# A change to a kernel

A Trainium2 kernel in Tile for eight cores. Each change is traced through the code before it is run; then its result is given, and at the end why.

## The inputs

From the reference program:

~~~python
kernel_name = 'mk_early_fusion_d1_tok_img1024_r4_550f61'
~~~

The reference program's inputs, by name, type and shape, before any split over the cores:

~~~text
x: bfloat16 [16, 3, 256, 256]
txt: bfloat16 [16, 128, 256]
L0_tok_scharr: bfloat16 [2, 1, 3, 3]
L0_attn_qkv_w: bfloat16 [768, 256]
L0_attn_qkv_b: bfloat16 [768]
L0_attn_proj_w: bfloat16 [256, 256]
L0_attn_proj_b: bfloat16 [256]
L0_ffn_gate_w: bfloat16 [8, 256]
L0_ffn_gate_b: bfloat16 [8]
L0_ffn_w1: bfloat16 [8, 256, 352]
L0_ffn_b1: bfloat16 [8, 352]
L0_ffn_w3: bfloat16 [8, 256, 352]
L0_ffn_b3: bfloat16 [8, 352]
L0_ffn_w2: bfloat16 [8, 352, 256]
L0_ffn_b2: bfloat16 [8, 256]
L0_ffn_sw1: bfloat16 [256, 352]
L0_ffn_sb1: bfloat16 [352]
L0_ffn_sw3: bfloat16 [256, 352]
L0_ffn_sb3: bfloat16 [352]
L0_ffn_sw2: bfloat16 [352, 256]
L0_ffn_sb2: bfloat16 [256]
~~~

## The kernel

This version passes the check below.

~~~python
import math
import numpy as np
import ml_dtypes
import concourse.bass as bass
from concourse import mybir
from concourse.replica_groups import get_cc_xor_peer_info
from concourse.dve_ops import TENSOR_TENSOR_REDUCE
BF = mybir.dt.bfloat16
F32 = mybir.dt.float32
FR = mybir.dt.float32r
F16 = mybir.dt.float16
I32 = mybir.dt.int32
U16 = mybir.dt.uint16
U32 = mybir.dt.uint32
AF = mybir.ActivationFunctionType
OP = mybir.AluOpType
AX = mybir.AxisListType
SHARD = ("core_a", "core_b", "hbm")
E, D, H, HEADS = 8, 256, 352, 16
HT = [(0, 128), (128, 128), (224, 128)]
CAP = 384
SCHEDULE = """
t0 t1 t0 wa f0 t1 f0 f0 f1 f0 f1 f0 f0 f1 wb f0 f1 f0 f0 f1 f0 f1 f0 f1 f0 f1 f1 f0
e0 f1 e0 e0 f1 e0 e0 f1 f1 e0 e0 e0 e0 e0 e1 e0 e1 e1 e1 e1 e1 e1 e1 e1 e1 e1
"""
PITCH = 392
ROUND16 = 1.5 * 2.0 ** 27
SLOPES = [(2.0 ** -0.5) ** k for k in range(1, 17)]
GRAY = (0.2989, 0.587, 0.114)
def input_shard_spec():
    return {"x": (SHARD, None, None, None), "txt": (SHARD, None, None)}
def _consts():
    bf = ml_dtypes.bfloat16
    p = np.arange(128)
    ident = np.eye(128, dtype=np.float32)
    eu = (p[None, :] == p[:, None] + 1).astype(np.float32)
    el = (p[None, :] == p[:, None] - 1).astype(np.float32)
    par = (p // 16) % 2
    before = (p[:, None] < p[None, :]).astype(np.float32)
    cb = np.concatenate([ident, eu, el, before, np.ones((128, 128))], axis=1).astype(bf)
    ch = np.concatenate([np.tile(p % 16, (128, 1)), np.tile(16 * np.arange(192), (128, 1))], axis=1).astype(np.float16)
    c = np.arange(192)
    rel = (p[:, None] - c[None, :]).astype(np.float32)
    ok = (rel <= 0) & (rel > -64)
    alibi = np.stack([np.where(ok, 4.0 * sl * rel, -1e30) for sl in SLOPES], axis=1).astype(bf)
    masks = np.stack([1.0 - par, par], axis=1).astype(np.float32)
    low = (p[:, None] % 16 == p[None, :] % 16).astype(np.float32)
    high = 1.0 * (p[:, None] // 16 == np.arange(8)[None, :])
    tok = (p[:, None] + 128 * np.arange(3)[None, :])
    base = np.tile(CAP * np.arange(8), (128, 1))
    iota8 = np.tile(np.arange(8), (128, 1))
    cf = np.concatenate([masks, ident, low, high, tok, base, iota8], axis=1).astype(np.float32)
    return cb, cf, ch, alibi.reshape(128, -1)
def kernel(tc, ins, outs):
    nc = tc.nc
    out = outs[0]
    cb_np, cf_np, ch_np, al_np = _consts()
    al_d = nc.inline_tensor(al_np, name="al")
    ch_d = nc.inline_tensor(ch_np, name="ch")
    cb_d = nc.inline_tensor(cb_np, name="cb")
    cf_d = nc.inline_tensor(cf_np, name="cf")
    with (
        tc.sbuf_pool(name="const", bufs=1) as cp,
        tc.sbuf_pool(name="work", bufs=2) as wp,
        tc.psum_pool(name="ps", bufs=6) as pp,
        tc.psum_pool(name="acc", bufs=1) as ap_,
    ):
        def ps(dtype=F32, cols=512):
            return pp.tile([128, cols], dtype, name="ps", tag="ps")
        half = cp.tile([128, 3], F32, name="half")
        nc.gpsimd.memset(half[:], -0.5)
        nc.scalar.preload_act_table_set("natural_log_exp_and_others")
        sc = cp.tile([128, 18], BF, name="sc")
        nc.scalar.dma_start(sc[:], ins["L0_tok_scharr"][:, :, :, :].rearrange("a b c d -> (a b c d)").partition_broadcast(128))
        cb = cp.tile([128, cb_np.shape[1]], BF, name="cbt")
        nc.scalar.dma_start(cb[:], cb_d[:, :])
        tokb = wp.tile([128, 7680], BF, name="tokb", tag="P1", bufs=1)
        xin = tokb[:, 0:3072].rearrange("p (b c n) -> p b c n", b=2, c=3)
        mats = tokb[:, 3072:7680].bitcast(FR).rearrange("p (a b n) -> p a b n", a=3, b=6)
        for b in range(2):
            nc.sync.dma_start(xin[:, b], ins["x"][b].rearrange("c (p t) w -> p c (t w)", t=2))
        cfull = cp.tile([128, cf_np.shape[1]], F32, name="cft")
        nc.scalar.dma_start(cfull[:], cf_d[:, :])
        ch = cp.tile([128, 320], F16, name="cht")
        nc.scalar.dma_start(ch[:], ch_d[:, :])
        txt = cp.tile([128, 2, 256], BF, name="txt")
        nc.sync.dma_start(txt[:], ins["txt"][:, :, :].rearrange("b p d -> p b d"))
        qkvw = cp.tile([128, 6, 256], BF, name="qkvw")
        nc.sync.dma_start(qkvw[:], ins["L0_attn_qkv_w"][:, :].rearrange("(o p) d -> p o d", p=128))
        W = cp.tile([128, HEADS, 192], BF, name="W")
        nc.sync.dma_start(W[:].rearrange("p h n -> p (h n)"), al_d[:, :])
        qkvb = cp.tile([6, 128], BF, name="qkvb")
        nc.sync.dma_start(qkvb[:], ins["L0_attn_qkv_b"][:].rearrange("(o p) -> o p", p=128))
        bvb = cp.tile([128, 256], BF, name="bvb")
        nc.sync.dma_start(bvb[:], ins["L0_attn_qkv_b"][512:768].partition_broadcast(128))
        projw = cp.tile([128, 2, 256], BF, name="projw")
        nc.sync.dma_start(projw[:], ins["L0_attn_proj_w"][:, :].rearrange("(o p) d -> p o d", p=128))
        pbb = cp.tile([128, 256], BF, name="pbb")
        nc.sync.dma_start(pbb[:], ins["L0_attn_proj_b"][:].partition_broadcast(128))
        gatew = cp.tile([8, 256], BF, name="gatew")
        nc.sync.dma_start(gatew[:], ins["L0_ffn_gate_w"][:, :])
        gbb = cp.tile([128, 8], BF, name="gbb")
        nc.sync.dma_start(gbb[:], ins["L0_ffn_gate_b"][:].partition_broadcast(128))
        bias = cp.tile([18, 352], BF, name="bias")
        nc.sync.dma_start(bias[0:8], ins["L0_ffn_b1"][:, :])
        nc.sync.dma_start(bias[8:16], ins["L0_ffn_b3"][:, :])
        nc.sync.dma_start(bias[16:17], ins["L0_ffn_sb1"][:].unsqueeze(0))
        nc.sync.dma_start(bias[17:18], ins["L0_ffn_sb3"][:].unsqueeze(0))
        b2a = cp.tile([9, 256], BF, name="b2a")
        nc.sync.dma_start(b2a[0:8], ins["L0_ffn_b2"][:, :])
        nc.sync.dma_start(b2a[8:9], ins["L0_ffn_sb2"][:].unsqueeze(0))
        w1 = cp.tile([128, 9, 2, 352], BF, name="w1")
        w3 = cp.tile([128, 9, 2, 352], BF, name="w3")
        w2 = cp.tile([128, 9, 3, 256], BF, name="w2")
        nc.sync.dma_start(w1[:, 8], ins["L0_ffn_sw1"][:, :].rearrange("(c p) h -> p c h", p=128))
        nc.sync.dma_start(w3[:, 8], ins["L0_ffn_sw3"][:, :].rearrange("(c p) h -> p c h", p=128))
        nc.sync.dma_start(w2[:, 8, 0:2], ins["L0_ffn_sw2"][0:256, :].rearrange("(c p) d -> p c d", p=128))
        nc.gpsimd.memset(w2[0:32, :, 2], 0.0)
        nc.sync.dma_start(w2[32:128, 8, 2], ins["L0_ffn_sw2"][256:352, :])
        for e0 in range(0, 8, 2):
            nc.sync.dma_start(w1[:, e0:e0 + 2], ins["L0_ffn_w1"][e0:e0 + 2].rearrange("e (c p) h -> p e c h", p=128))
            nc.sync.dma_start(w3[:, e0:e0 + 2], ins["L0_ffn_w3"][e0:e0 + 2].rearrange("e (c p) h -> p e c h", p=128))
            for e in (e0, e0 + 1):
                nc.sync.dma_start(w2[:, e, 0:2], ins["L0_ffn_w2"][e, 0:256].rearrange("(c p) d -> p c d", p=128))
            nc.sync.dma_start(w2[32:128, e0:e0 + 2, 2], ins["L0_ffn_w2"][e0:e0 + 2, 256:352].rearrange("e p d -> p e d"))
        ident, eu, el = cb[:, 0:128], cb[:, 128:256], cb[:, 256:384]
        before, ones = cb[:, 384:512], cb[:, 512:640]
        iota16, iotahi = ch[:, 0:128], ch[:, 128:320]
        cf = cfull[:]
        low, high, tok = cf[:, 130:258], cf[:, 258:266], cf[:, 266:269]
        base8, iota8 = cf[:, 269:277], cf[:, 277:285]
        msk, identf = cf[:, 0:2], cf[:, 2:130]
        s3 = cp.tile([128, 2, 3, 3], BF, name="s3")
        nc.vector.tensor_scalar(s3[:].rearrange("p a b c -> p (a b c)"), sc[:], 0.5, None, OP.mult)
        tmpm = wp.tile([128, 2, 6, 128], F32, name="tmpm", tag="P0", bufs=1)
        def bm(eng, dst, m, i):
            eng.tensor_tensor(
                dst.rearrange("p (a b) m -> p a b m", a=2),
                m.unsqueeze(1).unsqueeze(1).broadcast_to([128, 2, 3, 128]),
                s3[:, :, i, :].unsqueeze(3).broadcast_to([128, 2, 3, 128]),
                OP.mult)
        bm(nc.vector, mats[:, 0], ident, 1)
        bm(nc.vector, mats[:, 1], ident, 2)
        bm(nc.gpsimd, tmpm[:, 0], eu, 0)
        bm(nc.vector, mats[:, 2], ident, 0)
        bm(nc.gpsimd, tmpm[:, 1], el, 2)
        nc.vector.tensor_tensor(mats[:, 1], mats[:, 1], tmpm[:, 0], OP.add)
        nc.vector.tensor_tensor(mats[:, 2], mats[:, 2], tmpm[:, 1], OP.add)
        wT = cp.tile([128, 2, 768], BF, name="wT")
        pT = cp.tile([128, 2, 256], BF, name="pT")
        gT = cp.tile([128, 2, 8], FR, name="gT")
        qb = cp.tile([128, 6], F32, name="qb")
        bT = cp.tile([128, 3, 18], F32, name="bT")
        gray = cp.tile([128, 2, 2, 258], FR, name="gray")
        nc.gpsimd.memset(gray[:, :, :, 0:1].bitcast(F32), 0.0)
        nc.gpsimd.memset(gray[:, :, :, 257:258].bitcast(F32), 0.0)
        hres = cp.tile([128, 2, 3, 256], F32, name="hres")
        def tokenize(b):
            g0 = wp.tile([128, 512], F32, name="g0", bufs=1)
            nc.scalar.mul(g0[:], xin[:, b, 0], GRAY[0])
            g1 = wp.tile([128, 512], F32, name="g1", bufs=1)
            nc.vector.scalar_tensor_tensor(g1[:], xin[:, b, 1], GRAY[1], g0[:], OP.mult, OP.add)
            nc.vector.scalar_tensor_tensor(
                gray[:, b, :, 1:257], xin[:, b, 2].rearrange("p (t w) -> p t w", t=2), GRAY[2],
                g1[:].rearrange("p (t w) -> p t w", t=2), OP.mult, OP.add)
            yield
            for po in range(2):
                cv = ps()
                first = True
                for c in range(2):
                    for pi in range(2):
                        kind = 0 if pi == po else (1 if po == 0 else 2)
                        for dj in range(3):
                            nc.tensor.matmul(cv[:, c * 256:(c + 1) * 256], mats[:, kind, c * 3 + dj],
                                             gray[:, b, pi, dj:dj + 256], start=first,
                                             stop=(pi == 1 and dj == 2), skip_group_check=True)
                            first = False
                nc.vector.tensor_reduce(hres[:, b, po], cv[:].rearrange("p (c w) -> p w c", c=2), AX.X, OP.add,
                                        apply_absolute_value=True)
            nc.gpsimd.tensor_copy(hres[:, b, 2], txt[:, b])
        def layernorm(src, dst, tag):
            st = wp.tile([128, 3, 6], F32, name="st" + tag, tag="st")
            mv = wp.tile([128, 3, 2], F32, name="mv" + tag, tag="mv")
            for t_ in range(3):
                nc.vector.bn_stats(st[:, t_], src[:, t_])
                nc.vector.bn_aggr(mv[:, t_], st[:, t_])
            rs = wp.tile([128, 3], F32, name="rs" + tag, tag="rs")
            nc.gpsimd.tensor_scalar(rs[:], mv[:, :, 1], 1e-5, None, OP.add)
            nc.gpsimd.tensor_tensor(rs[:], rs[:], half[:], OP.pow)
            for t_ in range(3):
                nc.vector.tensor_scalar(dst[:, t_], src[:, t_], mv[:, t_, 0:1], rs[:, t_:t_ + 1], OP.subtract, OP.mult)
        h2 = cp.tile([128, 2, 3, 256], F32, name="h2")
        xn2T = cp.tile([128, 2, 384, 2], BF, name="xn2T")
        rwT = cp.tile([9, 2, 384], BF, name="rwT")
        nc.vector.memset(rwT[:], 1.0)
        rwk = cp.tile([128, 2, 2, 3], F32, name="rwk")
        idxA = cp.tile([128, 2, 192], U16, name="idxA")
        idxB = cp.tile([128, 2, 48], U16, name="idxB")
        cnt = cp.tile([1, 2, 8], I32, name="cnt")
        last_exp = None
        probs = [None, None]
        def front(b):
            nonlocal last_exp
            xn = wp.tile([128, 3, 256], BF, name="xn")
            layernorm(hres[:, b], xn, "a")
            hpb = hres[:, b]
            nc.gpsimd.tensor_tensor(hpb, hres[:, b], pbb[:].unsqueeze(1).broadcast_to([128, 3, 256]), OP.add)
            xnT = wp.tile([128, 2, 384], BF, name="xnT")
            for c in range(2):
                t = ps(BF, 1024)
                for k in range(3):
                    nc.tensor.transpose(t[:, k * 128:(k + 1) * 128], xn[:, k, c * 128:(c + 1) * 128], ident)
                nc.vector.tensor_copy(xnT[:, c, 0:256].rearrange("p (m o) -> p o m", o=2),
                                      t[:, 0:256].rearrange("p (o m) -> p o m", o=2))
                nc.scalar.copy(xnT[:, c, 256:384], t[:, 256:384])
            yield
            qT = wp.tile([128, 2, 384], BF, name="qT")
            kEO = wp.tile([128, 2, 2, 384], BF, name="kEO")
            va = wp.tile([128, 3, 16, 17], BF, name="va")
            for o in range(4):
                t = ps()
                for c in range(2):
                    nc.tensor.matmul(t[:, 0:384], wT[:, c, o * 128:(o + 1) * 128], xnT[:, c], start=(c == 0), stop=(c == 1))
                if o < 2:
                    nc.scalar.activation(qT[:, o], t[:, 0:384], AF.Identity, bias=qb[:, o:o + 1])
                else:
                    for e in range(2):
                        nc.vector.tensor_scalar(kEO[:, e, o - 2], t[:, 0:384], qb[:, o:o + 1], msk[:, e:e + 1], OP.add, OP.mult)
            nc.gpsimd.memset(va[:, :, :, 16:17], 1.0)
            for k in range(3):
                t = ps()
                for c in range(2):
                    nc.tensor.matmul(t[:, 0:256], xnT[:, c, k * 128:(k + 1) * 128], wT[:, c, 512:768], start=(c == 0), stop=(c == 1))
                nc.vector.tensor_tensor(va[:, k, :, 0:16], t[:, 0:256].rearrange("p (h d) -> p h d", h=16),
                                        bvb[:].rearrange("p (h d) -> p h d", h=16), OP.add)
            P = wp.tile([128, 16, 512], BF, name="P", tag="P%d" % b, bufs=1)
            probs[b] = P
            KT = [(0, 0, 192), (128, 192, 192), (256, 384, 128)]
            for e in range(2):
                for ct in range(2):
                    yield
                    ts = [ps() for g in range(4)]
                    for g in range(4):
                        h = ct * 8 + 2 * g + e
                        nc.tensor.matmul(ts[g][:, 0:384].rearrange("p (a n) -> p a n", a=2), ident,
                                         W[:, h].unsqueeze(1).broadcast_to([128, 2, 192]), start=True, stop=False, skip_group_check=True)
                        nc.tensor.matmul(ts[g][:, 384:512], ident, W[:, h, 0:128], start=False, stop=False, skip_group_check=True)
                    for k0, col, n in KT:
                        for g in range(4):
                            r = slice(32 * g, 32 * g + 32)
                            nc.tensor.matmul(ts[g][:, col:col + n], kEO[r, e, ct, k0:k0 + 128], qT[r, ct, k0:k0 + n],
                                             start=False, stop=(col == 384), skip_group_check=True)
                    for g in range(4):
                        h = ct * 8 + 2 * g + e
                        last_exp = nc.scalar.activation(P[:, h], ts[g][:], AF.Exp, scale=0.25)
            yield
            O = wp.tile([128, 6, 128], BF, name="O")
            ov = [ap_.tile([128, 512], F32, name="ov%d" % i, tag=("accA", "accB")[i]) for i in range(2)]
            def head_out(k, h, rows):
                bank = k if k < 2 else h // 8
                col = (h if k < 2 else 16 + h % 8) * 17
                return ov[bank][0:rows, col:col + 17]
            for k in range(3):
                for h in range(16):
                    nc.tensor.matmul(head_out(k, h, 128), P[:, h, KT[k][1]:KT[k][1] + 128], va[:, k, h],
                                     start=(h == 0 and k < 2), stop=(k == 0), skip_group_check=True)
            for k in range(1, 3):
                for h in range(16):
                    c0 = KT[k - 1][1] + 128
                    nc.tensor.matmul(head_out(k, h, 64), P[:, h, c0:c0 + 64], va[:, k - 1, h],
                                     start=False, stop=True, skip_group_check=True)
            rc = wp.tile([128, 2, 24], F32, name="rc")
            for i in range(2):
                o3 = ov[i][:, 0:408].rearrange("p (h d) -> p h d", h=24)
                nc.vector.reciprocal(rc[:, i], o3[:, :, 16])
                nc.vector.tensor_tensor(O[:, 3 * i:3 * i + 3].rearrange("p c (h d) -> p (c h) d", d=16), o3[:, :, 0:16],
                                        rc[:, i].unsqueeze(2).broadcast_to([128, 24, 16]), OP.mult)
            yield
            guard(b, rc, O, qT, kEO, va)
            yield
            OT = wp.tile([128, 2, 384], BF, name="OT")
            for c in range(2):
                t = ps(BF, 1024)
                for k in range(3):
                    nc.tensor.transpose(t[:, k * 128:(k + 1) * 128], O[:, ((0, 1), (3, 4), (2, 5))[k][c]], ident)
                nc.vector.tensor_copy(OT[:, c], t[:, 0:384])
            for k in range(3):
                t = ps()
                for c in range(2):
                    lt = OT[:, c, 256:384] if k == 2 else OT[:, c, 0:256].rearrange("p (m o) -> p o m", o=2)[:, k]
                    nc.tensor.matmul(t[:, 0:256], lt, pT[:, c], start=(c == 0), stop=(c == 1))
                nc.vector.tensor_tensor(h2[:, b, k], t[:, 0:256], hpb[:, k], OP.add)
            yield
            xn2 = wp.tile([128, 3, 256], F32, name="xn2", bufs=1)
            xn2R = wp.tile([128, 2, 384], FR, name="xn2R", bufs=1)
            layernorm(h2[:, b], xn2, "b")
            for c in range(2):
                t = ps()
                for k in range(3):
                    nc.tensor.transpose(t[:, k * 128:(k + 1) * 128], xn2[:, k, c * 128:(c + 1) * 128], identf)
                nc.vector.tensor_copy(xn2R[:, c], t[:, 0:384])
                nc.scalar.copy(xn2T[:, b, :, c], t[:, 0:384])
            yield
            t = ps()
            for k in range(3):
                for c in range(2):
                    nc.tensor.matmul(t[:, k * 8:k * 8 + 8], xn2R[:, c, k * 128:(k + 1) * 128], gT[:, c],
                                     start=(k == 0 and c == 0), stop=(c == 1), skip_group_check=True)
            lg = t[:, 0:24].rearrange("p (k e) -> p k e", k=3)
            mx = wp.tile([128, 3], F32, name="mx")
            nc.vector.tensor_reduce(mx[:], lg, AX.X, OP.max)
            sb = wp.tile([128, 3, 8], F32, name="sb")
            nc.vector.tensor_tensor(sb[:], lg, mx[:].unsqueeze(2).broadcast_to([128, 3, 8]), OP.subtract)
            nc.scalar.activation(sb[:], sb[:], AF.Exp)
            sm = wp.tile([128, 3], F32, name="sm")
            nc.vector.tensor_reduce(sm[:], sb[:], AX.X, OP.add)
            nc.vector.reciprocal(sm[:], sm[:])
            nc.vector.tensor_tensor(sb[:], sb[:], sm[:].unsqueeze(2).broadcast_to([128, 3, 8]), OP.mult)
            bi = wp.tile([128, 3, 8], F32, name="bi")
            nc.vector.tensor_tensor(bi[:], sb[:], gbb[:].unsqueeze(1).broadcast_to([128, 3, 8]), OP.add)
            m8 = wp.tile([128, 3, 8], F32, name="m8")
            for k in range(3):
                nc.vector.max(m8[:, k], bi[:, k])
            mi = wp.tile([128, 3, 8], U32, name="mi")
            for k in range(3):
                nc.vector.max_index(mi[:, k], m8[:, k], bi[:, k])
            mf = wp.tile([128, 3, 2], F32, name="mf")
            nc.vector.tensor_copy(mf[:], mi[:, :, 0:2])
            oh = wp.tile([128, 2, 3, 8], F32, name="oh")
            nc.vector.tensor_tensor(oh[:], iota8.unsqueeze(1).unsqueeze(1).broadcast_to([128, 2, 3, 8]),
                                    mf[:].rearrange("p t k -> p k t").unsqueeze(3).broadcast_to([128, 2, 3, 8]), OP.is_equal)
            m = wp.tile([128, 3, 8], BF, name="m")
            nc.vector.tensor_tensor(m[:], oh[:, 0], oh[:, 1], OP.add)
            t = ps()
            for k in range(3):
                nc.tensor.matmul(t[:, k * 8:k * 8 + 8], before, m[:, k], start=(k == 0), stop=(k == 0), skip_group_check=True)
                for kk in range(k):
                    nc.tensor.matmul(t[:, k * 8:k * 8 + 8], ones, m[:, kk], start=False, stop=(kk == k - 1), skip_group_check=True)
            for k in range(3):
                nc.tensor.matmul(t[0:1, 24:32], ones[:, 0:1], m[:, k], start=False, stop=(k == 2), skip_group_check=True)
            nc.vector.tensor_scalar(cnt[:, b], t[0:1, 24:32], 1.0, None, OP.max)
            sl8 = wp.tile([128, 3, 8], F32, name="sl8")
            nc.vector.tensor_tensor(sl8[:], t[:, 0:24].rearrange("p (k e) -> p k e", k=3), base8.unsqueeze(1).broadcast_to([128, 3, 8]), OP.add)
            slw = wp.tile([128, 2, 3, 8], F32, name="slw")
            nc.vector.tensor_tensor(slw[:], oh[:], sl8[:].unsqueeze(1).broadcast_to([128, 2, 3, 8]), OP.mult)
            slot = wp.tile([128, 6], F32, name="slot")
            nc.vector.tensor_reduce(slot[:], slw[:].rearrange("p k t e -> p (k t) e"), AX.X, OP.add)
            lo = wp.tile([128, 6], F32, name="lo")
            yield
            hi = wp.tile([128, 6], F32, name="hi")
            nc.vector.tensor_scalar(hi[:], slot[:], -7.5, ROUND16, OP.add, OP.add)
            nc.vector.tensor_scalar(hi[:], hi[:], -ROUND16, None, OP.add)
            nc.vector.tensor_tensor(lo[:], slot[:], hi[:], OP.subtract)
            L = wp.tile([128, 6, 128], F16, name="L", tag="g0", bufs=1)
            R = wp.tile([128, 6, 192], F16, name="R", tag="xn2", bufs=1)
            for q in range(6):
                (nc.gpsimd if q > 3 else nc.vector).tensor_scalar(L[:, q], iota16, lo[:, q:q + 1], None, OP.is_equal)
                nc.vector.tensor_scalar(R[:, q], iotahi, hi[:, q:q + 1], tok[:, q % 3:q % 3 + 1], OP.is_equal, OP.mult)
            yield
            t = ps()
            for q in range(6):
                nc.tensor.matmul(t[:, 0:192], L[:, q], R[:, q], start=(q == 0), stop=(q == 5))
            nc.vector.tensor_copy(idxA[:, b], t[:, 0:192])
            dB = wp.tile([128, 6, 8], F32, name="dB")
            nc.vector.tensor_tensor(dB[:], high.unsqueeze(1).broadcast_to([128, 6, 8]), slot[:].unsqueeze(2).broadcast_to([128, 6, 8]), OP.mult)
            t = ps()
            nc.tensor.matmul(t[:, 0:48], low, dB[:].rearrange("p q n -> p (q n)"), start=True, stop=True)
            nc.scalar.copy(idxB[:, b], t[:, 0:48])
            rwo = wp.tile([128, 2, 3, 8], F32, name="rwo")
            nc.vector.tensor_tensor(rwo[:], oh[:], sb[:].unsqueeze(1).broadcast_to([128, 2, 3, 8]), OP.mult)
            nc.vector.tensor_reduce(rwk[:, b].rearrange("p k t -> p (k t)"), rwo[:].rearrange("p k t e -> p (k t) e"), AX.X, OP.add)
            rw = wp.tile([128, 3, 8], BF, name="rw")
            nc.vector.tensor_tensor(rw[:], rwo[:, 0], rwo[:, 1], OP.add)
            t = ps(BF, 1024)
            for k in range(3):
                nc.tensor.transpose(t[0:8, k * 128:(k + 1) * 128], rw[:, k], ident)
            nc.vector.tensor_copy(rwT[0:8, b], t[0:8, 0:384])
        def guard(b, rc, O, qT, kEO, va):
            pass
        def weights_a():
            for c in range(2):
                t = ps(BF, 1024)
                for o in range(6):
                    nc.tensor.transpose(t[:, o * 128:(o + 1) * 128], qkvw[:, o, c * 128:(c + 1) * 128], ident)
                nc.scalar.copy(wT[:, c], t[:, 0:768])
            t = ps(BF, 1024)
            nc.tensor.transpose(t[:, 16:22], qkvb[:, :], ident[0:6, 0:6])
            nc.vector.tensor_copy(qb[:], t[:, 16:22])
        def weights_b():
            t = ps(BF, 1024)
            for c in range(2):
                for o in range(2):
                    nc.tensor.transpose(t[:, c * 256 + o * 128:c * 256 + (o + 1) * 128], projw[:, o, c * 128:(c + 1) * 128], ident)
            nc.scalar.copy(pT[:].rearrange("p c o -> p (c o)"), t[:, 0:512])
            t = ps(BF, 1024)
            for c in range(2):
                nc.tensor.transpose(t[:, c * 8:(c + 1) * 8], gatew[:, c * 128:(c + 1) * 128], ident[0:8, 0:8])
            for j, (o, n) in enumerate(HT):
                nc.tensor.transpose(t[0:n, 32 + 18 * j:50 + 18 * j], bias[:, o:o + n], ident[0:18, 0:18])
            nc.vector.tensor_copy(gT[:].rearrange("p c e -> p (c e)"), t[:, 0:16])
            nc.vector.tensor_copy(bT[:].rearrange("p c e -> p (c e)"), t[:, 32:86])
        def once(f):
            f()
            yield
        wa, wb = once(weights_a), once(weights_b)
        def step(g, n=1):
            for _ in range(n):
                next(g, None)
        every = cp.tile([128, 8, 2, 768], BF, name="every")
        mine = cp.tile([128, 2, 768], BF, name="mine")
        outv = out[:, :, :].rearrange("(r b) n d -> b r n d", b=2)
        def send(cc, b, sem):
            total = sum(bin(get_cc_xor_peer_info(q, q).peer_dma_mask).count("1") for q in range(8))
            for arm in tc.SwitchCoreId([mybir.EngineType.Pool, mybir.EngineType.SP], n=128):
                r = arm.logical % 8
                peer = get_cc_xor_peer_info(arm.logical, r)
                cc.remote_dma(every[:, r, b], mine[:, b], remote_sem=cc.sems[sem], pid=peer.peer_pid,
                              routing_id=peer.peer_routing_id, dma_engine_mask=peer.peer_dma_mask)
                if r == 0:
                    cc.wait_inc(cc.sems[sem], total, acquire=[every[:, :, b]])
                    nc.sync.dma_start(outv[b][:, 0:256].rearrange("r (p t) d -> p r (t d)", t=2), every[:, :, b, 0:512])
                    nc.sync.dma_start(outv[b][:, 256:384].rearrange("r p d -> p r d"), every[:, :, b, 512:768])
        first_silu = True
        with tc.collective(replica_groups=[list(range(8))], shared_outs=[every[:]], sems=2) as cc:
            regs = {}
            for eng, nm in ((nc.tensor, "pe"), (nc.scalar, "act"), (nc.vector, "dve")):
                regs[nm] = [eng.alloc_register("cnt_%s%d" % (nm, i)) for i in range(8)]
            def ffn(b):
                nonlocal first_silu
                accA = ap_.tile([128, 512], F32, name="accA", tag="accA")
                accB = ap_.tile([128, 512], F32, name="accB", tag="accB")
                acc = [accA[:, 0:256], accA[:, 256:512], accB[:, 0:256]]
                for k in range(3):
                    nc.tensor.matmul(acc[k], rwT[:, b, k * 128:(k + 1) * 128], b2a[:], start=(k != 1), stop=False, skip_group_check=True)
                for j, (o, n) in enumerate(HT):
                    A1, A3 = ps(), ps()
                    for A, w in ((A3, w3), (A1, w1)):
                        for c in range(2):
                            nc.tensor.matmul(A[:, 0:384], w[:, 8, c, o:o + n], xn2T[:, b, :, c], start=(c == 0), stop=(c == 1))
                    u3 = wp.tile([128, 384], BF, name="u3s", bufs=2)
                    nc.scalar.activation(u3[:], A3[:, 0:384], AF.Identity, bias=bT[:, j, 17:18])
                    u = wp.tile([128, 384], BF, name="us", bufs=2)
                    nc.vector.scalar_tensor_tensor(u[:], A1[:, 0:384], bT[:, j, 16:17], u3[:], OP.add, OP.mult)
                    s = wp.tile([128, 384], BF, name="ss", bufs=3)
                    si = nc.scalar.activation(s[:], u[:], AF.Silu)
                    if first_silu:
                        first_silu = False
                        tc.add_manual_dep(si.ins, last_exp.ins.name, mybir.DependencyInfo(mybir.DependencyClass.NoSync, mybir.DependencyReason.DATA), reason="table order")
                    for k in range(3):
                        nc.tensor.matmul(acc[k], s[:, k * 128:(k + 1) * 128], w2[:, 8, j], start=False, stop=(j == 2), skip_group_check=True)
                for k in range(3):
                    nc.vector.tensor_tensor(h2[:, b, k], acc[k], h2[:, b, k], OP.add)
                yield
                shp = {}
                for eng, nm, pats in ((nc.tensor, "pe", (1, 2)), (nc.scalar, "act", (1, 2, 3)), (nc.vector, "dve", (1, 2, 3))):
                    rg = regs[nm]
                    eng.reg_load(rg, cnt[0:1, b])
                    vals = [eng.snap(r, min_val=1, max_val=CAP) for r in rg]
                    for pi, pat in enumerate(pats):
                        sh = [eng.shape_register(8 * pi + i) for i in range(8)]
                        for i in (0, 4):
                            eng.move_shape(sh[i:i + 4], [[(PITCH, 3), (1, v)] if pat == 3 else [(pat, v)] for v in vals[i:i + 4]])
                        shp[nm, pat] = sh
                oeT = probs[b][:].rearrange("p h n -> p (h n)")[:, 0:8 * CAP * 2].rearrange("p (e n c) -> p e n c", e=8, c=2)
                def up(e):
                    xg = wp.tile([128, CAP, 2], BF, name="xg", bufs=8)
                    nc.gpsimd.indirect_copy(xg[:].rearrange("p n c -> p (n c)").bitcast(F32), xn2T[:, b].rearrange("p n c -> p (n c)").bitcast(F32), idxA[:, b, e * 24:(e + 1) * 24], True)
                    pe1, pe2 = shp["pe", 1][e], shp["pe", 2][e]
                    ac1, ac2, ac3 = shp["act", 1][e], shp["act", 2][e], shp["act", 3][e]
                    dv1, dv2, dv3 = shp["dve", 1][e], shp["dve", 2][e], shp["dve", 3][e]
                    u1 = wp.tile([128, 3, PITCH], BF, name="u1", bufs=2)
                    u3 = wp.tile([128, 3, PITCH], BF, name="u3", bufs=2)
                    for j, (o, n) in enumerate(HT):
                        A1, A3 = ps(), ps()
                        for A, w in ((A3, w3), (A1, w1)):
                            for c in range(2):
                                nc.tensor.matmul(A[:, 0:CAP].shape_from_register(pe1), w[:, e, c, o:o + n],
                                                 xg[:, :, c].shape_from_register(pe2), start=(c == 0), stop=(c == 1))
                        nc.scalar.activation(u3[:, j, 0:CAP].shape_from_register(ac1), A3[:, 0:CAP].shape_from_register(ac1), AF.Identity,
                                             bias=bT[:, j, 8 + e:9 + e])
                        nc.vector.tensor_scalar(u1[:, j, 0:CAP].shape_from_register(dv1), A1[:, 0:CAP].shape_from_register(dv1), bT[:, j, e:e + 1], None, OP.add)
                    nc.vector.custom_op(TENSOR_TENSOR_REDUCE, out=u3[:, :, 0:CAP].shape_from_register(dv3), in0=u1[:, :, 0:CAP].shape_from_register(dv3),
                                        in1=u3[:, :, 0:CAP].shape_from_register(dv3), s1=1.0)
                    nc.scalar.activation(u1[:, :, 0:CAP].shape_from_register(ac3), u3[:, :, 0:CAP].shape_from_register(ac3), AF.Silu)
                    return u1
                def down(e, u1):
                    pe1 = shp["pe", 1][e]
                    ac1, ac2 = shp["act", 1][e], shp["act", 2][e]
                    dv1, dv2 = shp["dve", 1][e], shp["dve", 2][e]
                    for c in range(2):
                        Dn = ap_.tile([128, 512], F32, name="Dn", tag=("accA", "accB")[c])
                        for j in range(3):
                            nc.tensor.matmul(Dn[:, 0:CAP].shape_from_register(pe1), w2[:, e, j, c * 128:(c + 1) * 128],
                                             u1[:, j, 0:CAP].shape_from_register(pe1), start=(j == 0), stop=(j == 2))
                        if c == 0:
                            nc.scalar.activation(oeT[:, e, :, c].shape_from_register(ac2), Dn[:, 0:CAP].shape_from_register(ac1), AF.Copy)
                        else:
                            nc.vector.tensor_copy(oeT[:, e, :, c].shape_from_register(dv2), Dn[:, 0:CAP].shape_from_register(dv1))
                prev = None
                for e in range(8):
                    cur = up(e)
                    if prev is not None:
                        down(e - 1, prev)
                    prev = cur
                    yield
                down(7, prev)
                yield
                cg = wp.tile([128, 2, 384, 2], BF, name="cg", tag="xn")
                nc.gpsimd.indirect_copy(cg[:].rearrange("p q n c -> p (q n c)").bitcast(F32),
                                        oeT.rearrange("p e n c -> p (e n c)").bitcast(F32), idxB[:, b], True)
                for q in range(2):
                    t = ps(BF, 1024)
                    for k in range(3):
                        for c in range(2):
                            nc.tensor.transpose(t[:, k * 256 + c * 128:k * 256 + (c + 1) * 128], cg[:, q, k * 128:(k + 1) * 128, c], ident)
                    for k in range(3):
                        dst = h2[:, b, k] if q == 0 else mine[:, b, k * 256:(k + 1) * 256]
                        nc.vector.scalar_tensor_tensor(dst, t[:, k * 256:(k + 1) * 256], rwk[:, b, q, k:k + 1], h2[:, b, k], OP.mult, OP.add)
                send(cc, b, b)
            t0, t1, f0, f1, e0, e1 = tokenize(0), tokenize(1), front(0), front(1), ffn(0), ffn(1)
            for g in SCHEDULE.split():
                step({"t0": t0, "t1": t1, "f0": f0, "f1": f1, "e0": e0, "e1": e1, "wa": wa, "wb": wb}[g])
~~~

## The check

Each version is built for the chip and then run in the instruction-level simulator with its race detector on. The run must end, and the outputs must be finite and agree with the reference within bounds. A version can fail by a data race, a semaphore race, a deadlock, NaN or inf, wrong values, a read of memory that it has not written, or a refusal by the build. The simulator fills memory that was never written with NaN and refuses most reads of bytes that still belong to an earlier tile. Tile gives a tile its slot at its first write; tiles of one tag take their slots in the order in which the code first writes them, while other ready work may be reordered; a deadlock over slots is found when the kernel is built.

## Change 1, to the kernel above

~~~diff
--- before.py
+++ after.py
@@ -19,6 +19,8 @@
 E, D, H, HEADS = 8, 256, 352, 16
 HT = [(0, 128), (128, 128), (224, 128)]
 CAP = 384
+SUM_RECIP_MIN, SUM_RECIP_MAX = 1e-30, 1e25
+ENGINES = (mybir.EngineType.PE, mybir.EngineType.Activation, mybir.EngineType.DVE)
 SCHEDULE = """
 t0 t1 t0 wa f0 t1 f0 f0 f1 f0 f1 f0 f0 f1 wb f0 f1 f0 f0 f1 f0 f1 f0 f1 f0 f1 f1 f0
 e0 f1 e0 e0 f1 e0 e0 f1 f1 e0 e0 e0 e0 e0 e1 e0 e1 e1 e1 e1 e1 e1 e1 e1 e1 e1
@@ -275,8 +277,9 @@
                 nc.vector.reciprocal(rc[:, i], o3[:, :, 16])
                 nc.vector.tensor_tensor(O[:, 3 * i:3 * i + 3].rearrange("p c (h d) -> p (c h) d", d=16), o3[:, :, 0:16],
                                         rc[:, i].unsqueeze(2).broadcast_to([128, 24, 16]), OP.mult)
-            yield
-            guard(b, rc, O, qT, kEO, va)
+            flag = in_range(rc)
+            yield
+            guard(flag, O, qT, kEO, va)
             yield
             OT = wp.tile([128, 2, 384], BF, name="OT")
             for c in range(2):
@@ -375,8 +378,54 @@
             for k in range(3):
                 nc.tensor.transpose(t[0:8, k * 128:(k + 1) * 128], rw[:, k], ident)
             nc.vector.tensor_copy(rwT[0:8, b], t[0:8, 0:384])
-        def guard(b, rc, O, qT, kEO, va):
-            pass
+        def in_range(rc):
+            r = rc[:].rearrange("p a h -> p (a h)")
+            ge = wp.tile([128, 48], F32, name="ge")
+            nc.vector.tensor_scalar(ge[:], r, SUM_RECIP_MIN, None, OP.is_ge)
+            ok = wp.tile([128, 48], BF, name="ok")
+            nc.vector.scalar_tensor_tensor(ok[:], r, SUM_RECIP_MAX, ge[:], OP.is_le, OP.mult)
+            t = ps()
+            nc.tensor.matmul(t[0:1, 0:48], ones[:, 0:1], ok[:], start=True, stop=True)
+            flag = wp.tile([1, 1], I32, name="flag")
+            with nc.allow_low_precision("counts up to 6144 are exact"):
+                nc.vector.tensor_reduce(flag[:], t[0:1, 0:48], AX.X, OP.add)
+            return flag
+        def guard(flag, O, qT, kEO, va):
+            good = nc.values_load(flag[0:1, 0:1], engines=ENGINES, min_val=0, max_val=48 * 128)
+            with tc.If(good < 48 * 128):
+                for h in range(HEADS):
+                    ct, g, e = h // 8, (h % 8) // 2, h % 2
+                    r = slice(32 * g, 32 * g + 32)
+                    for k in range(3):
+                        sc_ = ps()
+                        lo_ = 128 if k == 0 else 0
+                        nc.tensor.matmul(sc_[:, 128:256], W[:, h, 0:128], ident, start=True, stop=False, skip_group_check=True)
+                        nc.tensor.matmul(sc_[:, 128:256], qT[r, ct, k * 128:(k + 1) * 128], kEO[r, e, ct, k * 128:(k + 1) * 128],
+                                         start=False, stop=True, skip_group_check=True)
+                        st = wp.tile([128, 256], F32, name="st_", tag="g0", bufs=1)
+                        if k > 0:
+                            nc.tensor.matmul(sc_[0:64, 0:128], W[:, h, 128:192], ident, start=False, stop=False, skip_group_check=True)
+                            nc.tensor.matmul(sc_[0:64, 0:128], qT[r, ct, k * 128:k * 128 + 64], kEO[r, e, ct, (k - 1) * 128:k * 128],
+                                             start=False, stop=True, skip_group_check=True)
+                            nc.vector.memset(st[:, 0:128], -1e30)
+                            nc.vector.tensor_copy(st[0:64, 0:128], sc_[0:64, 0:128])
+                        nc.vector.tensor_copy(st[:, 128:256], sc_[:, 128:256])
+                        mm = wp.tile([128, 2], F32, name="mm")
+                        nc.vector.tensor_reduce(mm[:, 0:1], st[:, lo_:256], AX.X, OP.max)
+                        nc.vector.tensor_scalar(mm[:, 0:1], mm[:, 0:1], -0.25, None, OP.mult)
+                        pq = wp.tile([128, 2, 256], BF, name="pq", tag="g1", bufs=1)
+                        nc.scalar.activation(pq[:, 0, lo_:256], st[:, lo_:256], AF.Exp, bias=mm[:, 0:1], scale=0.25)
+                        tp = ps(BF, 1024)
+                        for i in range(lo_ // 128, 2):
+                            nc.tensor.transpose(tp[:, i * 128:(i + 1) * 128], pq[:, 0, i * 128:(i + 1) * 128], ident)
+                        nc.vector.tensor_copy(pq[:, 1, lo_:256], tp[:, lo_:256])
+                        ov = ps()
+                        for i in range(lo_ // 128, 2):
+                            nc.tensor.matmul(ov[:, 0:17], pq[:, 1, i * 128:(i + 1) * 128], va[:, k - 1 + i, h],
+                                             start=(i == lo_ // 128), stop=(i == 1))
+                        nc.vector.reciprocal(mm[:, 1:2], ov[:, 16:17])
+                        blk = ((0, 1), (3, 4), (2, 5))[k][h // 8]
+                        nc.vector.tensor_scalar(O[:, blk, (h % 8) * 16:(h % 8) * 16 + 16], ov[:, 0:16], mm[:, 1:2], None, OP.mult)
         def weights_a():
             for c in range(2):
                 t = ps(BF, 1024)
@@ -463,7 +512,7 @@
                         shp[nm, pat] = sh
                 oeT = probs[b][:].rearrange("p h n -> p (h n)")[:, 0:8 * CAP * 2].rearrange("p (e n c) -> p e n c", e=8, c=2)
                 def up(e):
-                    xg = wp.tile([128, CAP, 2], BF, name="xg", bufs=8)
+                    xg = wp.tile([128, CAP, 2], BF, name="xg", bufs=7)
                     nc.gpsimd.indirect_copy(xg[:].rearrange("p n c -> p (n c)").bitcast(F32), xn2T[:, b].rearrange("p n c -> p (n c)").bitcast(F32), idxA[:, b, e * 24:(e + 1) * 24], True)
                     pe1, pe2 = shp["pe", 1][e], shp["pe", 2][e]
                     ac1, ac2, ac3 = shp["act", 1][e], shp["act", 2][e], shp["act", 3][e]
~~~

### Trace

1. The hunks in order.
 - Hunk 1 adds `SUM_RECIP_MIN`, `SUM_RECIP_MAX` and `ENGINES`. `SCHEDULE` stays as it was.
 - Hunk 2, in `front`: `flag = in_range(rc)` before the yield, and `guard(flag, O, qT, kEO, va)` after it.
 - Hunk 3, `in_range`: tiles `ge`, `ok`, `flag` in `wp` and one `ps` tile.
 - Hunk 3, `guard`: a register load on three engines and a `tc.If` block. It uses `ps` tiles `sc_`, `tp`, `ov`, then `st_` under `tag="g0", bufs=1`, `pq` under `tag="g1", bufs=1`, and `mm`. It rewrites 16-column pieces of `O`.
 - Hunk 4: `xg` goes from 8 slots to 7.

2. `in_range`: who writes what it reads? `nc.vector.reciprocal(rc[:, i], o3[:, :, 16])` fills both halves of `rc`, 48 columns over 128 partitions. `ge` and `ok` are written whole. The matmul with `ones[:, 0:1]` gives a [1, 48] row of counts up to 128, exact in fp32. The reduce totals at most 6144 = 48*128, written as I32 under `allow_low_precision`. Both VectorE inputs of the `ok` instruction start at partition 0. A NaN fails a comparison and so lowers the count. This closes on the values.

3. `guard` operands. `engines=ENGINES` names PE, Activation and DVE. The body issues `nc.tensor`, `nc.scalar` and `nc.vector` only, so each engine in the branch has the count. For k=0, `lo_` is 128 and only `st[:, 128:256]` is written and read. For k>0, columns 0:128 get the memset to -1e30 and then rows 0:64 from PSUM. Each `sc_` tile begins with a 128-row `start=True` matmul. By the Trainium skill's page on PSUM that clears the bits of the whole bank over four quadrants, so the later `start=False` write to columns 0:128 overwrites and the next one adds. No unwritten read appears.

4. The output mapping: `blk = ((0, 1), (3, 4), (2, 5))[k][h // 8]` matches the block table used for `OT`. For k=1, h=9 the block is 4 and the columns are 16:32. `head_out` puts k=1, h=9 at index 9 of bank 1, so `O[:, 3:6]` block 4, columns 16:32. It agrees.

5. Tag `g1`: earlier users are the two `g1` tiles of `tokenize`, each last read in the same segment by the `gray` instruction, before any `guard`. Within `guard`, each `pq` is finished by the `ov` matmuls of its own trip. Slot size is 2048 bytes against 1024 for `pq`. It closes.

6. Tag `g0`, one slot: users are `g0` in `tokenize`, `st_` in `guard`, and `L = wp.tile([128, 6, 128], F16, name="L", tag="g0", bufs=1)` in `front`. Question: is an `L` still live when a `guard` first writes `st_`? This needs the segments of `front`.
 - 1: layernorm and `xnT`.
 - 2: qkv, up to the first yield in the score loop.
 - 3 to 6: four score groups.
 - 7: `ov`, `O`, `in_range`.
 - 8: `guard`.
 - 9: `OT` and `h2`.
 - 10: `xn2` and its transposes.
 - 11: gating, up to the yield after `lo`.
 - 12: `hi`, `L`, `R`.
 - 13: the `idxA` matmuls that read `L`, and the rest.

7. The first schedule line, counted from its entries: f0(1), t1, f0(2), f0(3), f1(1), f0(4), f1(2), f0(5), f0(6), f1(3), wb, f0(7), f1(4), f0(8), f0(9), f1(5), f0(10), f1(6), f0(11), f1(7), f0(12), f1(8), f1(9), f0(13). That is 13 steps of `f0` and 9 of `f1`, and the line ends with f0's last segment.

8. `guard(0)` at f0(8): the previous users of `g0` are the two `tokenize` tiles. t1's first step is the second entry of the schedule and its `g0` is read there by the `g1` instruction. The slot is free, and inside the loop each `st_` is read by its own trip's reduce and Exp. No problem at this point.

9. `guard(1)` at f1(8): f0(12) comes just before and writes all six `L[:, q]`. Their only reader, `nc.tensor.matmul(t[:, 0:192], L[:, q], R[:, q], ...)`, is in f0(13), traced after f1(8) and f1(9). So the first write of `st_` in `guard(1)`, the copy `nc.vector.tensor_copy(st[:, 128:256], sc_[:, 128:256])` of trip h=0, k=0, needs the slot that `L` of b=0 holds until f0(13).

10. Could the scheduler move f0(13)'s matmuls ahead of the block? Those matmuls write `t = ps()`, a tile of tag `ps` with six slots. Tiles of one tag are first written in code order. `guard(1)` takes its 48 trips' `sc_`, `tp` and `ov` from the same tag, 144 tiles in all, and all of them precede f0(13)'s `t`. So `t` cannot be first written until the last `ov` of `guard(1)` has been. That write comes after every `st_`.

11. The cycle: `st_` of trip h=0, k=0 waits for `L`(0) to be released; the release waits for f0(13)'s matmul; that matmul waits for its `ps` slot, behind the rest of `guard(1)`, which includes the first `tp`. This `tp` transposes a `pq` made from that same `st_`. Besides, instructions in a `tc.If` block cannot be interleaved with those outside, so the matmul could not be placed in the block's middle. The cycle does not depend on whether the branch is taken, because slots are assigned at build.

12. `R` under tag `xn2`: the next `xn2` write is f1(10), after f0(13), so that tag does not add a second cycle. `flag`, `ge`, `ok` and `mm` have two slots each and short lives.

13. `xg` with 7 slots: `up(7)` reuses the slot of `up(0)` and the next batch follows on. Each `xg` is read only by matmuls in its own `up`, and `down` does not touch it. No cycle. Space shrinks by one 1536-byte slot, while the new small tiles take under that in raw bytes.

14. Weighing: the arithmetic, the operands and the block mapping hold. The `g0` cycle of steps 9 to 11 follows from fixed code order in two tags, holds on every schedule, and is met while the kernel is built. The forecast is a slot deadlock at `st_` in `guard(1)`.

Verdict before the run: it deadlocks (chance of passing: 5 in 100).

### Result

The version deadlocked.

~~~text
concourse.bass_interp.DeadlockException: Deadlock detected!
Tile st__2007 (needed by I-2003, BassTileConditionalBlock from kernel.py::395) is waiting for a slot of tag 'g0' of pool 'work' (bufs=1); all of that tag's slots are held by L_1977.
If the tiles on a line above must be live at the same time, raise bufs= for their tag or give some of them another tag.
Core 0, ins I-3014, InstMatmult from kernel.py::288 deadlocked waiting for instruction I-2209, InstTensorScalarPtr from kernel.py::428 to complete in instruction I-3014
Core 0, ins I-3014, InstMatmult from kernel.py::288 deadlocked waiting for instruction I-2272, InstTensorScalarPtr from kernel.py::428 to complete in instruction I-3014
Core 0, ins I-3014, InstMatmult from kernel.py::288 deadlocked waiting for instruction I-3008, InstMatmult from kernel.py::424 to start in instruction I-3014
Core 0, ins I-3015, InstMatmult from kernels/tile_own_136903828
~~~

## Trying a fix

Steps 9 to 11 found this fault: `st__2007`, needed by the block at 395 (`tc.If`), waits for the `g0` slot held by `L_1977`. I-3014 at 288 is the `OT` transpose waiting for `guard`'s `O` writes at 428 and matmul at 424. The message is cut afterwards. While `st_` shares the one-slot tag `g0` with `L`, `guard` must not fall between `L` and its reader; reordering `SCHEDULE` costs no space.

~~~diff
--- before.py
+++ after.py
@@ -23,5 +23,5 @@
 ENGINES = (mybir.EngineType.PE, mybir.EngineType.Activation, mybir.EngineType.DVE)
 SCHEDULE = """
-t0 t1 t0 wa f0 t1 f0 f0 f1 f0 f1 f0 f0 f1 wb f0 f1 f0 f0 f1 f0 f1 f0 f1 f0 f1 f1 f0
+t0 t1 t0 wa f0 t1 f0 f0 f1 f0 f1 f0 f0 f1 wb f0 f1 f0 f0 f1 f0 f1 f0 f1 f0 f0 f1 f1
 e0 f1 e0 e0 f1 e0 e0 f1 f1 e0 e0 e0 e0 e0 e1 e0 e1 e1 e1 e1 e1 e1 e1 e1 e1 e1
 """
~~~

The line now ends f0(12), f0(13), f1(8), f1(9). The readers of `L` are traced before `guard(1)`, so their `ps` tile no longer queues behind the block. `L` of b=1 comes in f1(12), after both guards. Step counts stay 13 and 9, and no tile grows. The remaining risk is some fault inside the conditional block. It looks small. Chance of passing: 87 in 100.

The patched version was refused by the build.

~~~text
[INTERNAL_ERROR] [NCC_INLA001] Unhandled exception with message: === BIR verification failed ===
Reason: Instruction output is consumed by FP32r matmult I-217 but is not rounded to FP32r
Instruction: I-114
Opcode: DMACopy
Instruction Source: (DMACopy: I-114)Source Kernel "test_kernel:timed_kernel"File "kernel.py",line 83
~~~

### A second try, on top of the first

The slot deadlock is gone: this run got past it, and a second fault that it hid now shows. Line 83 is the DMA into `xin[:, b]`, and the verifier says that the FP32r matmul I-217 consumes its output. The exact bytes do not overlap: `xin` is columns 0:3072 of `tokb` and `mats` is 3072:7680. But both are views of one tile, and the convolution matmuls, likely I-217, read `mats`. The kernel without the guard passed, so the added `tc.If` likely makes the verifier judge writers by whole tensor. A repair has to give the FP32r operand a tile with rounded writers only. `tmpm` and `xin` feed no matmul, so they can share tag `P0` (12288 of 16384 bytes), leaving `mats` alone in `P1`.

~~~diff
--- before.py
+++ after.py
@@ -77,7 +77,7 @@
         cb = cp.tile([128, cb_np.shape[1]], BF, name="cbt")
         nc.scalar.dma_start(cb[:], cb_d[:, :])
-        tokb = wp.tile([128, 7680], BF, name="tokb", tag="P1", bufs=1)
+        tokb = wp.tile([128, 6144], BF, name="tokb", tag="P0", bufs=1)
         xin = tokb[:, 0:3072].rearrange("p (b c n) -> p b c n", b=2, c=3)
-        mats = tokb[:, 3072:7680].bitcast(FR).rearrange("p (a b n) -> p a b n", a=3, b=6)
+        mats = wp.tile([128, 3, 6, 128], FR, name="mats", tag="P1", bufs=1)
         for b in range(2):
             nc.sync.dma_start(xin[:, b], ins["x"][b].rearrange("c (p t) w -> p c (t w)", t=2))
@@ -135,5 +135,5 @@
         s3 = cp.tile([128, 2, 3, 3], BF, name="s3")
         nc.vector.tensor_scalar(s3[:].rearrange("p a b c -> p (a b c)"), sc[:], 0.5, None, OP.mult)
-        tmpm = wp.tile([128, 2, 6, 128], F32, name="tmpm", tag="P0", bufs=1)
+        tmpm = tokb[:, 3072:6144].bitcast(F32).rearrange("p (a b n) -> p a b n", a=2, b=6)
         def bm(eng, dst, m, i):
             eng.tensor_tensor(
~~~

Every writer of `mats` is now a VectorE instruction with an FP32r output, so a whole-tensor judgement finds no DMA. Both tags keep the 16384-byte size set by `P`, so space is unchanged. `tokb` is last read by `t1(1)` and `mats` by `t1(2)`, before `f0(3)` and `f1(3)` write `P`, so no slot cycle appears. The risk is a verifier that goes by address, where the later `P` would still share bytes with `mats`, or that objects to the memsets of `gray`. Chance of passing: 66 in 100.

The patched version passed the check.

The patched version passed, so the slot cycle and the refusal are both gone; it was not run on a chip. The patch cures both for the check and gives up only the old trace order: f1(8) and f1(9) now follow f0(13). That `tc.If` "likely makes the verifier judge writers by whole tensor" is a guess. The second try's "has to give the FP32r operand a tile with rounded writers only" is too strong: the F32 memsets still write parts of `gray`, which the same matmuls read, and the build accepts them. That try adds no rounding; it only moves `mats`, `xin` and `tmpm` to other tiles. `st_` still shares `g0` with `L`, so a later `SCHEDULE` edit could bring the cycle back.

## Why change 1 failed

Two stated rules decide the deadlock: tiles of one tag are first written in code order, and an `If` is scheduled as one unit. Before the change `guard` was `pass`. It took no `g0` slot and no `ps` tile, so `L` could stay live across f1(8).

The second fault follows the verifier's rule, as its message states it: an output that an FP32r matmul consumes must be rounded to FP32r. The DMA into `xin` is not rounded, and `xin` and `mats` were disjoint views of one tile, `tokb`. The writers of `mats` were VectorE instructions with FP32r outputs before the patch too; with `mats` in a tile of its own, the build accepts it. The kernel before the change was accepted with the shared tile, so sharing alone does not bring the refusal. What in the changed program made the verifier connect this DMA with I-217 is not settled.

On a chip. The build stops while the instructions are being ordered, so no program exists and nothing reaches a chip.

The trace in hindsight. The forecast was right. Steps 6 to 11 decided it and hold: the `g0` users, the count of 13 `f0` and 9 `f1` steps, `L` live across f1(8), and the 144 `ps` tiles (48 trips of three). Step 8 holds too: the schedule begins `t0 t1`, and the `g1` instruction of that t1 step reads its `g0`.

The patched version passed with 7 slots for `xg`, so the space of step 13 suffices.

The trace stopped at the deadlock and did not look at the FP32r operands, where the first try met a refusal. The pass of the patched version does not show that the branch was taken.

To carry over. When a new tile borrows a one-slot tag inside a block that is scheduled whole, walk the interleaving schedule and check that the tag's current holder has its last reader traced before that block, counting other shared tags such as `ps` that would hold that reader back. Where the build ties an FP32r matmul to an unrounded writer of other bytes of its operand's tile, giving the operand a tile of its own is a repair to try.
